# A change to a kernel

A Trainium2 kernel in raw Bass. Each change is traced through the code before it is run; then its result is given, and at the end why.

## The inputs

From the reference program:

~~~python
kernel_name = 'mk_metaformer_d2_conv_nchw256_r4_7bec02'
~~~

The reference program's inputs, by name, type and shape:

~~~text
x: float32 [16, 64, 16, 16]
L0_conv_w_qkv: float32 [768, 64]
L0_conv_w_out: float32 [64, 256]
L0_conv_b_out: float32 [64]
L0_ffn_W_gat: float32 [64, 16]
L0_ffn_att_src: float32 [4, 4]
L0_ffn_att_dst: float32 [4, 4]
L0_ffn_b_gat: float32 [16]
L0_ffn_ln_gamma: float32 [16]
L0_ffn_ln_beta: float32 [16]
L0_ffn_W1: float32 [4, 64, 128]
L0_ffn_b1: float32 [4, 128]
L0_ffn_W2: float32 [4, 128, 64]
L0_ffn_b2: float32 [4, 64]
L0_ffn_edge_index: int32 [2, 262144]
L1_conv_W_qkv: float32 [384, 64]
L1_conv_W_out: float32 [64, 128]
L1_conv_b_out: float32 [64]
L1_conv_g_norm: float32 [64]
L1_conv_g_out: float32 [64]
L1_ffn_Wg: float32 [64, 8]
L1_ffn_bg: float32 [8]
L1_ffn_W1: float32 [8, 64, 256]
L1_ffn_b1: float32 [8, 256]
L1_ffn_W2: float32 [8, 256, 64]
L1_ffn_b2: float32 [8, 64]
~~~

## The kernel

This version passes the check below. Parts that the changes do not touch are left out, as marked.

~~~python
from contextlib import ExitStack
import concourse.bass as bass
from concourse import mybir
F32 = mybir.dt.float32
BF16 = mybir.dt.bfloat16
I32 = mybir.dt.int32
ALU = mybir.AluOpType
ACT = mybir.ActivationFunctionType
X = mybir.AxisListType.X
RMAX = bass.bass_isa.ReduceOp.max
P = 128
B, C, HW = 16, 64, 256
NODES = B * HW
NT = NODES // P
QT = 8
NQ = NT // QT
QB = 4
HEADS, NE0 = 4, 4
F0 = HEADS * NE0
HID0 = 128
NE1, HID1 = 8, 256
NH1 = HID1 // P
# ... lines 23 to 39 stand in the diff
FD = 2 * HEADS
FH = FV // 2
HEAD_DIM = 32
LN_C_EPS, LN_T_EPS, LN_EPS, RMS_EPS = 1e-6, 1e-5, 1e-5, 1e-12
SLOPE = 0.2
def metaformer(nc, ins, table_s, table_d, out):
    (x, w_qkv0, w_out0, b_out0, W_gat, att_src, att_dst, b_gat, ln_gamma, ln_beta, W1_0, b1_0, W2_0, b2_0,
     edges, w_qkv1, w_out1, b_out1, g_norm, g_out, Wg, bg, W1_1, b1_1, W2_1, b2_1) = ins
    with ExitStack() as ctx:
        def sb(name, shape, dt=F32):
            return ctx.enter_context(nc.sbuf_tensor(name, shape, dt))
        sems = {}
        def sem(name):
            if name not in sems:
                sems[name] = ctx.enter_context(nc.semaphore(name))
            return sems[name]
        PS = ctx.enter_context(nc.psum_tensor("PS", [P, 8, 512], F32))
# ... lines 57 to 64 stand in the diff
        blocks = sb("blocks", [P, P])
        before = sb("before", [P, NE1, NE1])
        mhalf = sb("mhalf", [P, NT])
# ... lines 68 to 72 left out
        b1r0 = sb("b1r0", [NE0, P])
# ... lines 74 to 76 left out
        cols = sb("cols", [P, 3 * C + NE0 + NE1 * NH1])
        woT0 = cols[:, 0:2 * C].rearrange("p (g c) -> p g c", g=2)
        woT1 = cols[:, 2 * C:3 * C].rearrange("p (g c) -> p g c", g=1)
        b1c0 = cols[:, 3 * C:3 * C + NE0]
        b1c1 = cols[:, 3 * C + NE0:]
        wgat = sb("wgat", [C, FS + HEADS])
        attr = sb("attr", [C, 2, F0])
        attm = sb("attm", [C, 2, F0])
        w1_0 = sb("w1_0", [C, NE0, HID0])
        w2_0 = sb("w2_0", [HID0, NE0, C])
        b2x3 = sb("b2x3", [3 * NE1, C])
        b2s = sb("b2s", [3 * NE1, 3, C], BF16)
# ... lines 89 to 94 stand in the diff
        bo0 = sb("bo0", [P, C])
        bo1 = sb("bo1", [P, C])
        go1 = sb("go1", [P, C])
        gn1 = sb("gn1", [C, 1])
        gat_rows = sb("gat_rows", [P, 3, F0])
# ... lines 100 to 105 stand in the diff
        xst = xca[:, :].bitcast(BF16).rearrange("p (a n) -> p a n", a=2)
        nmx = sb("nmx", [P, 8, QB])
        ksum = sb("ksum", [P, 2, B])
        rks = sb("rks", [P, 2, B])
        big = sb("big", [P, 12800])
        oute = sb("oute", [P, NT, NE0, C])
        wide = oute[:, :, :, :].rearrange("p t e c -> p (t e c)")
        Ys = [wide[0:C, 4096 * k:4096 * (k + 1)].rearrange("p (g b n) -> p g b n", g=2, b=B) for k in range(2)]
        ek = big[:, 0:2048].rearrange("p (a n) -> p a n", a=2)
        ekt = big[:, 2048:4096].rearrange("p (a t n) -> p a t n", a=2, t=QT)
        ctxT = big[:, 4096:8192].rearrange("p (g b n) -> p g b n", g=2, b=B)
        T = big[:, 8192:10240].rearrange("p (g b n) -> p g b n", g=2, b=B)
        MT = big[0:C, 10240:11264].rearrange("p (b n) -> p b n", b=B)
# ... lines 119 to 129 stand in the diff
        gT = wide[0:3 * NE1, 6144:8192].bitcast(BF16)
        xs = wide[:, 0:4096].bitcast(BF16).rearrange("p (t a c) -> p t a c", t=NT, a=4)
        keys = sb("keys", [P, GC * (1 + REST)])
        rows = keys[:, GC:GC + EC]
        big2 = sb("hist_dst", [P, EC // 2])
        dhi_h = big2[:, :].bitcast(BF16)
        dlo_h = sb("dlo_h", [P, EC], BF16)
        w1_1 = keys[:, 0:NE1 * HID1]
# ... lines 138 to 166 stand in the diff
        block = ctx.enter_context(nc.Block())
        def turned(j):
# ... lines 169 to 171 left out
        def qe(u):
            return big[:, 4096 + 512 * (u % 4):4096 + 512 * (u % 4 + 1)].rearrange("p (k d) -> p k d", d=HEAD_DIM)
        def bc(ap, axis, n):
            a = ap.unsqueeze(axis)
            shape = list(a.shape)
            shape[axis] = n
            return a.broadcast_to(shape)
        def nth(it, a):
            return it * NB + (a + 1)
        def row(v, n=P):
            return v.unsqueeze(0).broadcast_to([n, v.shape[0]])
        @block.sync
        def _(sp):
# ... lines 185 to 189 left out
            for dst, src in (
# ... lines 191 to 195 left out
                (bo0[:, :], row(b_out0)),
# ... lines 197 to 199 left out
            assert n == 8
            for dst, src in (
                (wgat[:, HEADS:FS], W_gat),
                (attr[:, 0, :], row(att_src.rearrange("a b -> (a b)"), C)),
# ... lines 204 to 210 stand in the diff
                sp.dma_start(dst, src).then_inc(sem("ffn0_weights_in"), 16)
                n += 1
            assert n == 17
            for dst, src in (
                (b2x3[0:NE1, :], b2_1), (b2x3[NE1:2 * NE1, :], b2_1), (b2x3[2 * NE1:, :], b2_1),
                (wg[0:C, :], Wg), (wg[C:P, :], Wg), (bgb[:, :], row(bg)),
                (bo1[:, :], row(b_out1)), (go1[:, :], row(g_out)),
# ... lines 218 to 221 left out
            assert n == 26
            sp.wait_ge(sem("tables_made"), 1)
            sp.dma_start(table_s.rearrange("(t p) f -> p t f", p=P), tab_s[:, :, :]).then_inc(sem("tables_out"), 16)
            sp.dma_start(table_d.rearrange("(t p) f -> p t f", p=P), tab_d[:, :, :]).then_inc(sem("tables_out"), 16)
            sp.wait_ge(sem("tables_out"), 32)
            sp.dma_start(last[:, :], table_s[NODES - 1:NODES, :].broadcast_to([P, FS])).then_inc(sem("last_in"), 16)
# ... lines 228 to 239 left out
        def _(pool):
            nc.gpsimd.memset(ident[:, :], 0.0).then_inc(sem("const0"), 1)
            nc.gpsimd.memset(before[:, :, :], 1.0).then_inc(sem("const0"), 1)
            nc.gpsimd.iota(iota_i[:, :], [[1, P]], base=0, channel_multiplier=0).then_inc(sem("const0"), 1)
            nc.gpsimd.memset(zeros[:, :], 0.0).then_inc(sem("zeros_made"), 1)
            nc.gpsimd.memset(ones[:, :], 1.0).then_inc(sem("ones_made"), 1)
            nc.gpsimd.memset(pick[:, :, :], 0.0).then_inc(sem("pick_steps"), 1)
            nc.gpsimd.memset(keys[:, GC + EC:], 0.0).then_inc(sem("pad_made"), 1)
            nc.gpsimd.memset(mhalf[:, :], -0.5).then_inc(sem("zeros_made"), 1)
            pool.wait_ge(sem("const0"), 3)
# ... lines 250 to 258 left out
            def split_weights():
# ... lines 260 to 276 left out
                for k in range(4):
                    cs = slice(512 * k, 512 * (k + 1))
                    split(w1_1[:, cs], 512, [w1s[:, j, cs] for j in range(3)], rsc[:, 0, :], rsc[:, 1, :])
                    split_step(nc.gpsimd.tensor_copy(w1s[C:P, 2, cs], w1s[C:P, 0, cs]))
                nc.gpsimd.memset(rsc[:, 0, 0:1], 0.0).then_inc(sem("weights_split"), 1)
# ... lines 282 to 292 left out
            pool.wait_ge(sem("score_max"), 1)
            nc.gpsimd.partition_all_reduce(gmax[:, 1, :], gmax[:, 0, :], P, RMAX).then_inc(sem("score_all"), 1)
# ... lines 295 to 315 stand in the diff
                gathers(t, t)
            pool.wait_ge(sem("flag_made"), 1)
            left = nc.gpsimd.value_load(flagi[0:1, 0:1], min_val=0, max_val=1)
            with nc.gpsimd.If(left > 0):
                with nc.gpsimd.Fori(0, REST) as g:
                    pool.wait_ge(sem("decoded"), g + 2)
                    nc.gpsimd.sem_inc(sem("staging_seen"), 1)
                    with nc.gpsimd.Fori(0, ITERS) as t:
                        gathers((g + 1) * ITERS + t, t)
# ... lines 325 to 334 left out
        def _(act):
# ... lines 336 to 340 left out
            nc.scalar.copy(wkvT0[:, :], PS[0:C, 4, :]).then_inc(sem("weights_made"), 1)
            nc.scalar.copy(wqkvT1[:, :], PS[0:C, 5, 0:384]).then_inc(sem("weights_made"), 1)
            nc.scalar.copy(cols[:, 0:3 * C], PS[:, 6, 0:3 * C]).then_inc(sem("weights_made"), 1)
            nc.scalar.copy(cols[:, 3 * C:], PS[:, 6, 3 * C:3 * C + NE0 + NE1 * NH1]).then_inc(sem("weights_made"), 1)
# ... lines 345 to 368 left out
            def second_half(L, u):
# ... lines 370 to 372 left out
                nc.scalar.copy(ekt[:, u % 2, 4:8, :], PS[:, 5, :].rearrange("p (t n) -> p t n", n=P))\
                    .then_inc(sem(f"{L}_ekt_a"), 1)
            channel_major("ln0")
            pixel_softmax("c0", 2)
            for h in range(2):
                act.wait_ge(sem("c0_mmade"), h + 1)
                nc.scalar.copy(MT[:, 8 * h:8 * (h + 1), :], PS[0:C, 6 + h, :].rearrange("p (b n) -> p b n", n=C))\
# ... lines 380 to 384 left out
            def edge_exps(it, a):
                act.wait_ge(sem("edge_scores"), nth(it, a))
                act.wait_ge(sem("const0"), 3)
                nc.scalar.activation(val[:, a % 2, :, F0:FV], es[:, a % 2, 2, :, :], ACT.Exp)\
                    .then_inc(sem("edge_exps"), 1)
# ... lines 390 to 403 stand in the diff
            with nc.scalar.If(left > 0):
                with nc.scalar.Fori(0, REST) as g:
                    with nc.scalar.Fori(0, ITERS) as t:
                        for a in range(NB):
                            edge_exps((g + 1) * ITERS + t, a)
            act.wait_ge(sem("gate_in0"), 1)
            nc.scalar.activation(sc[:, 2, :, 0:NE0], sc[:, 1, :, 0:NE0], ACT.Exp).then_inc(sem("gate_exp0"), 1)
            channel_major("ln2", gn1[:, 0:1])
            for u in range(8):
# ... lines 413 to 415 left out
                nc.scalar.copy(qc[:, 512 * u:512 * (u + 1)], PS[:, 2 + u % 2, :]).then_inc(sem("qc_made"), 1)
            pixel_softmax("c1", 1)
            def copy_out(k):
                act.wait_ge(sem("x3_turned"), k + 1)
                nc.scalar.copy(ob[0:C, 512 * k:512 * (k + 1)], PS[0:C, k % 2, :]).then_inc(sem("x3_made"), 1)
            for k in range(8):
                copy_out(k)
                for a in range(2):
                    act.wait_ge(sem("xs_turned"), 2 * k + a + 1)
                    nc.scalar.copy(xst[:, a, 512 * k:512 * (k + 1)], turned(2 * k + a)).then_inc(sem("xst_made"), 1)
            act.wait_ge(sem("gate_in1"), 1)
            nc.scalar.activation(sc[:, 2, :, :], sc[:, 1, :, :], ACT.Exp).then_inc(sem("gate_exp1"), 1)
            for k in range(4):
                act.wait_ge(sem("g_turned"), k + 1)
                nc.scalar.copy(gT[:, 1024 * k:1024 * (k + 1)], gates_turned(k)).then_inc(sem("gT_made"), 1)
# ... lines 431 to 438 left out
        def _(pe):
            mm, tr = nc.tensor.matmul, nc.tensor.transpose
# ... lines 441 to 461 left out
            tr(PS[:, 6, 3 * C + NE0:3 * C + NE0 + n1], b1r1[:, :], ident[0:n1, 0:n1]).then_inc(sem("weights_turned"), 1)
# ... lines 463 to 529 left out
            for h in range(2):
                for g in range(2):
                    ins = mm(PS[0:C, 6 + h, :], wq0[:, g, :], T[:, g, 8 * h:8 * (h + 1), :].rearrange("p b n -> p (b n)"),
# ... lines 533 to 535 left out
            for q in range(NQ):
                for i in range(QT):
                    t = QT * q + i
                    ins = mm(PS[:, q, C * i:C * (i + 1)], xc[:, P * t:P * (t + 1)], MT[:, t // 2, :], start=True, stop=True)
# ... lines 540 to 543 left out
            W24 = FS + HEADS
            for t in range(NT):
                ins = mm(PS[:, t // 16, W24 * (t % 16):W24 * (t % 16 + 1)], xc[:, P * t:P * (t + 1)], wgat[:, :],
                         start=True, stop=True)
# ... lines 548 to 553 stand in the diff
            mm(PS[:, 2, 0:LO], zeros[:, 0:P], zeros[:, 0:LO], start=True, stop=False).then_inc(sem("sums_cleared"), 1)
            for name in ["prod_used"] * 2 + ["hist_used"] * HB:
                mm(PS[:, 7, 0:P], zeros[:, 0:P], zeros[:, 0:P], start=True, stop=True).then_inc(sem(name), 1)
            def scatter(it, a):
                pe.wait_ge(sem("prod_made"), nth(it, a))
                pe.wait_ge(sem("const0"), 3)
                for j in range(EB):
                    for k in range(2):
# ... lines 562 to 596 stand in the diff
                with nc.tensor.Fori(0, REST) as g:
                    with nc.tensor.Fori(0, ITERS) as t:
                        for a in range(NB):
                            scatter((g + 1) * ITERS + t, a)
            for k in range(2):
                mm(PS[:, k, 0:FH * LO], zeros[:, 0:P], zeros[:, :], start=False, stop=True)
            mm(PS[:, 2, 0:LO], zeros[:, 0:P], zeros[:, 0:LO], start=False, stop=True)\
                .then_inc(sem("sums_made"), 1)
            channel_major("ln2", lambda: None)
            for u in range(8 + 1):
                if u < 8:
# ... lines 608 to 610 left out
                    for i in range(4):
                        t = 4 * u + i
                        ins = mm(PS[:, u % 2, P * i:P * (i + 1)], xc[:, P * t:P * (t + 1)], wqkvT1[:, 0:P],
# ... lines 614 to 700 left out
        def _(dve):
            V = nc.vector
            steps = [0]
            def then(ins):
                steps[0] += 1
                ins.then_inc(sem("dve_steps"), 1)
                dve.wait_ge(sem("dve_steps"), steps[0])
# ... lines 708 to 712 left out
            then(ins)
            dve.wait_ge(sem("const0"), 3)
            then(V.tensor_copy(iota[:, :], iota_i[:, :]))
# ... lines 716 to 738 stand in the diff
                ki, hi_i, lo_i = deci[:, 0, :], deci[:, 1, :], deci[:, 2, :]
                yield V.tensor_scalar(dec[:, 1, :], k0, 0.5, None, ALU.is_gt)
                yield V.tensor_scalar(ki, k0, -1.0, 0.0, ALU.add, ALU.max)
                yield V.tensor_scalar(idx_s[:, :], ki, 12, None, ALU.logical_shift_right)
                yield V.tensor_scalar(idx_d[:, :], ki, NODES - 1, None, ALU.bitwise_and)
                yield V.tensor_scalar(hi_i, idx_d[:, :], P - 1, None, ALU.bitwise_and)
                yield V.tensor_scalar(lo_i, idx_d[:, :], 7, None, ALU.logical_shift_right)
                yield V.scalar_tensor_tensor(out=k, in0=hi_i, scalar=1.0, in1=dec[:, 1, :], op0=ALU.add, op1=ALU.mult)
                yield V.tensor_scalar(dhi[:, :], k, -1.0, None, ALU.add)
                yield V.tensor_copy(dlo[:, :], lo_i)
            DECODE_STEPS = 8
            def edges_ready():
                V.tensor_reduce(flagf[:, 0:1], rows, X, ALU.max).then_inc(sem("rest_max"), 1)
# ... lines 752 to 794 left out
            def pixel_attention(L, G, yscale, between=lambda u: None):
# ... lines 796 to 817 left out
                if G == 1:
                    then(V.tensor_scalar(rks[:, 0, :], rks[:, 0, :], HEAD_DIM ** -0.5, None, ALU.mult))
                for c in range(NQ * G + 1):
                    if c < NQ * G:
                        g, q = c // NQ, c % NQ
                        dve.wait_ge(sem(f"{L}_cmade"), c + 1)
                        V.tensor_tensor(ctxT[:, g, QB * q:QB * (q + 1), :],
                                        PS[:, 6 + c % 2, :].rearrange("p (b n) -> p b n", n=P), bc(blocks[:, :], 1, QB),
                                        ALU.mult).then_inc(sem(f"{L}_ctx"), 1)
                    if c >= 1:
                        g, q = (c - 1) // NQ, (c - 1) % NQ
                        dve.wait_ge(sem(f"{L}_tmade"), c)
                        V.tensor_tensor(T[:, g, QB * q:QB * (q + 1), :],
                                        PS[:, 4 + (c - 1) % 2, 0:QB * C].rearrange("p (b n) -> p b n", n=C),
                                        bc(rks[:, g, QB * q:QB * (q + 1)], 2, C), ALU.mult).then_inc(sem(f"{L}_t"), 1)
            def between0(u):
# ... lines 834 to 840 stand in the diff
            dve.wait_ge(sem("conv_weights_in"), 128)
            then(V.tensor_tensor(xt[:, :, :], xt[:, :, :], bc(bo0[:, :], 1, NT), ALU.add))
            def add_attention(q):
                dve.wait_ge(sem("c0_out"), q + 1)
                T8 = slice(QT * q, QT * (q + 1))
                then(V.tensor_tensor(xt[:, T8, :], xt[:, T8, :], PS[:, q, :].rearrange("p (t c) -> p t c", c=C), ALU.add))
            dve.wait_ge(sem("ffn0_weights_in"), 144)
            then(V.tensor_tensor(attm[:, :, :], attr[:, :, :], bc(wgat[:, HEADS:FS], 1, 2), ALU.mult))
            for k, c in ((0, 0), (1, FS)):
# ... lines 850 to 855 stand in the diff
                src = PS[:, k, 0:16 * W24].rearrange("p (t f) -> p t f", f=W24)
                V.tensor_copy(tab_s[:, 16 * k:16 * (k + 1), :], src[:, :, 0:FS]).then_inc(sem("tables_read"), 1)
                V.tensor_copy(tab_d[:, 16 * k:16 * (k + 1), 0:HEADS], src[:, :, FS:W24]).then_inc(sem("tables_read"), 1)
            dve.wait_ge(sem("tables_read"), 4)
            V.tensor_reduce(gmax[:, 0, :], tab_s[:, :, 0:HEADS].rearrange("p t h -> p h t"), X, ALU.max)\
                .then_inc(sem("score_max"), 1)
            dve.wait_ge(sem("score_all"), 1)
            then(V.tensor_tensor(nod[:, 4, :, :], tab_d[:, :, 0:HEADS], bc(gmax[:, 1, :], 1, NT), ALU.add))
            V.scalar_tensor_tensor(out=tab_d[:, :, HEADS:FD], in0=nod[:, 4, :, :], scalar=SLOPE, in1=nod[:, 4, :, :],
                                   op0=ALU.mult, op1=ALU.max).then_inc(sem("tables_made"), 1)
# ... lines 866 to 868 left out
            ad, guard = tab_d[:, :, 0:HEADS], tab_d[:, :, HEADS:FD]
            for k in range(2):
                if k:
                    dve.wait_ge(sem("last_in"), 16)
                a = tab_s[:, :, 0:HEADS] if k == 0 else bc(last[:, 0:HEADS], 1, NT)
# ... lines 874 to 878 left out
                    else:
                        ins.then_inc(sem("node_scores"), 1)
# ... lines 881 to 886 stand in the diff
                    n[0] += 1
                    ins.then_inc(sem("dve_edge"), 1)
# ... lines 889 to 911 stand in the diff
                                         ALU.is_equal))
                    step(V.tensor_tensor(one_lo[:, b, :, :], bc(dlo[:, bass.ds(c0, EB)], 2, LO),
                                         bc(iota[:, 0:LO], 1, EB), ALU.is_equal))
# ... lines 915 to 927 stand in the diff
            with V.If(left > 0):
                with V.Fori(0, REST) as g:
                    for n, ins in enumerate(decode(GC + g * GC)):
# ... lines 931 to 935 left out
                    V.sem_inc(sem("decode_seen"), 1)
                    with V.Fori(0, ITERS) as t:
                        edge_block((g + 1) * ITERS + t, t, False)
            dve.wait_ge(sem("node_exps"), 2)
            h_self, h_last = tab_s[:, :, HEADS:FS], last[:, HEADS:FS]
            def by_head(ap):
                return ap.rearrange("p t (h e) -> p t h e", e=NE0)
# ... lines 943 to 967 left out
            V.tensor_scalar(red[:, 2, :], red[:, 0, :], 1.0 / F0, LN_EPS, ALU.mult, ALU.add).then_inc(sem("gat_var"), 1)
# ... lines 969 to 974 left out
            def gates(n, N, s1, s2, parts=False):
# ... lines 976 to 982 left out
                then(V.tensor_reduce(sc[:, 3, :, 0:N], over, X, ALU.add))
                then(V.tensor_reduce(red[:, 4, :], s, X, ALU.max))
                V.tensor_tensor(sc[:, 1, :, 0:N], s, bc(red[:, 4, :], 2, N), ALU.subtract).then_inc(sem(f"gate_in{n}"), 1)
                dve.wait_ge(sem(f"gate_exp{n}"), 1)
                then(V.scalar_tensor_tensor(out=sc[:, 2, :, 0:N], in0=sc[:, 3, :, 0:N], scalar=1.5,
                                            in1=sc[:, 2, :, 0:N], op0=ALU.is_lt, op1=ALU.mult))
                then(V.tensor_reduce(red[:, 5, :], sc[:, 2, :, 0:N], X, ALU.add))
                then(V.reciprocal(red[:, 6, :], red[:, 5, :]))
                g = sc[:, 3, :, 0:N]
                then(V.tensor_tensor(g, sc[:, 2, :, 0:N], bc(red[:, 6, :], 2, N), ALU.mult))
                if parts:
                    then(V.tensor_copy(gparts[:, :, 0, :], g))
                    then(V.tensor_tensor(sc[:, 1, :, :], g, gparts[:, :, 0, :], ALU.subtract))
                    then(V.tensor_copy(gparts[:, :, 1, :], sc[:, 1, :, :]))
                    V.tensor_tensor(gparts[:, :, 2, :], sc[:, 1, :, :], gparts[:, :, 1, :], ALU.subtract)\
                        .then_inc(sem("gates1"), 1)
# ... lines 999 to 1005 stand in the diff
                T8 = slice(QT * q, QT * (q + 1))
                then(V.tensor_tensor(xt[:, T8, :], xt[:, T8, :], sq[:, T8, :], ALU.add))
            dve.wait_ge(sem("layer1_weights_in"), 144)
            then(V.tensor_scalar(gn1[:, :], gn1[:, :], float(C) ** 0.5, None, ALU.mult))
            then(V.tensor_scalar(go1[:, :], go1[:, :], float(C) ** 0.5, None, ALU.mult))
# ... lines 1011 to 1016 left out
            for u in range(8):
# ... lines 1018 to 1022 left out
                V.tensor_tensor(qe(u), src, bc(red[:, 4, 0:16], 2, HEAD_DIM), ALU.subtract).then_inc(sem("q_shifted"), 1)
# ... lines 1024 to 1026 left out
                V.tensor_tensor(qe(u), qe(u), bc(red[:, 6, 0:16], 2, HEAD_DIM), ALU.mult).then_inc(sem("q_soft"), 1)
# ... lines 1028 to 1043 left out
            for q in range(NQ):
# ... lines 1045 to 1050 left out
                V.tensor_tensor(xs[:, T8, 3, :], sq[:, T8, :], xs[:, T8, 1, :], ALU.subtract).then_inc(sem("xs_made"), 1)
# ... lines 1052 to 1055 left out
            def last_sum(n):
                dve.wait_ge(sem("h1_used"), NE1 * NH1 * (n + 1))
                y = ob[0:C, 512 * n:512 * (n + 1)]
                V.tensor_tensor(y, y, PS[0:C, 5 + n % 2, :], ALU.add).then_inc(sem("y_made"), 1)
            for m in range(8 * NE1 * NH1):
# ... lines 1061 to 1063 left out
                V.tensor_tensor(h, h, PS[:, 3 + (m // NH1) % 2, :], ALU.mult).then_inc(sem("h1_gated"), 1)
# ... lines 1065 to 1075 left out
def kernel(**inputs):
# ... lines 1077 to 1086 left out
    table_s = nc.dram_tensor("table_s_dram", (NODES, FS), F32, kind="Internal").ap()
    table_d = nc.dram_tensor("table_d_dram", (NODES, FD), F32, kind="Internal").ap()
# ... lines 1089 to 1091 left out
~~~

## The check

Each version is built for the chip and then run in the instruction-level simulator with its race detector on. The run must end, and the outputs must be finite and agree with the reference within bounds. A version can fail by a data race, a semaphore race, a deadlock, NaN or inf, wrong values, a read of memory that it has not written, or a refusal by the build. The simulator fills memory that was never written with NaN and refuses most reads of bytes that still belong to an earlier tile. The race detector takes semaphore waits and drains, with what follows from them, as order. Queue order serves between TensorE's matmuls and transposes, except in the row-tile case below; on another engine it does not order a compute instruction's write after an earlier compute instruction's read, whatever the distance. It also counts as data races, when nothing orders them, two engines on one PSUM bank and 32-partition quadrant, reads included; two matmuls from different row tiles of one tiling mode into one bank and quadrant; and two Pool instructions in which different Q7 cores both read or both write the same 16 partitions, the cores being counted from each operand's start partition. A wait on an engine's compute instruction covers its earlier compute instructions. Most reads of SBUF or PSUM bytes last written under another tensor's name are refused, padding included.

## Change 1, to the kernel above

~~~diff
--- before.py
+++ after.py
@@ -23,17 +23,22 @@
 RING = 8
 NEDGE = 262144
 EC = NEDGE // P
-SEGS, ROUNDS, TOP = 2, 12, 8
-SEG = EC // SEGS
-GC = SEGS * ROUNDS * TOP
-EB = 6
-NB = 4
+TOP = 8
+ROUNDS = (2,) * 8 + (1,) * 5
+GC = sum(ROUNDS) * TOP
+EB = 7
+NB = 6
 ITC = NB * EB
+RB = 3
 ITERS = GC // ITC
 REST = -(-EC // GC)
 HC = 16
-HB = EC // HC // ITERS // NB
-XT0 = NODES // ITERS
+HB = 5
+HI = NB * HB
+HP = EC // HC - ITERS * HI
+XT0 = 512
+G0 = NODES // XT0 // ITERS
+OT = XT0 // P
 LO = NODES // P
 FV = F0 + HEADS
 FS = HEADS + F0
@@ -57,8 +62,9 @@
         ident = sb("ident", [P, P])
         ident_b = sb("ident_b", [P, P], BF16)
         zeros = sb("zeros", [P, FH * LO])
-        ones = sb("ones", [1, P])
-        b2row = sb("b2row", [1, NE0 * C])
+        ones = sb("ones", [3, P], BF16)
+        b2row = sb("b2row", [3, NE0 * C])
+        b2bias = sb("b2bias", [3, NE0 * C], BF16)
         iota_i = sb("iota_i", [P, P], I32)
         iota = sb("iota", [P, P])
         iota_h = sb("iota_h", [P, P, HC], BF16)
@@ -89,6 +95,8 @@
         pick = sb("pick", [3 * NE1, NE1, P], BF16)
         wg_s = sb("wg_s", [P, 3, NE1], BF16)
         rsc = sb("rsc", [P, 2, 512])
+        b2rest = rsc[0:3, 0, 0:NE0 * C]
+        b2parts = rsc[0:3, 1, 0:NE0 * C * 3 // 2].bitcast(BF16).rearrange("p (k n) -> p k n", k=3)
         gparts = sb("gparts", [P, NT, 3, NE1], BF16)
         wg = sb("wg", [P, NE1])
         bgb = sb("bgb", [P, NE1])
@@ -100,6 +108,7 @@
         xt = sb("xt", [P, NT, C])
         xn = sb("xn", [P, NT, C])
         sq = sb("sq", [P, NT, C])
+        num = sb("num", [P, 2, NT, FV])
         red = sb("red", [P, 8, NT])
         xca = sb("xca", [P, NODES])
         xc = xca[0:C, :]
@@ -119,11 +128,12 @@
         qc = wide[:, 0:4096]
         prod = big[:, 0:2 * EB * FV * LO].rearrange("p (a j f l) -> p a j f l", a=2, j=EB, f=FV)
         hoff = 2 * EB * FV * LO
-        hw, hl = P * HC // 2, LO * HC // 2
-        hist_hi = [big[:, hoff + (hw + hl) * a:hoff + (hw + hl) * a + hw].bitcast(BF16)
-                   .rearrange("p (h c) -> p h c", c=HC) for a in range(HB)]
-        hist_lo = [big[:, hoff + (hw + hl) * a + hw:hoff + (hw + hl) * (a + 1)].bitcast(BF16)
-                   .rearrange("p (h c) -> p h c", c=HC) for a in range(HB)]
+        hw = (P + LO) * HC // 2
+        free = [big[:, hoff + hw * k:hoff + hw * (k + 1)] for k in range(3)]
+        free += [sq[:, :, :].rearrange("p t c -> p (t c)")[:, 0:hw], num[:, :, :, :].rearrange("p a t f -> p (a t f)")]
+        assert len(free) == HB
+        hist = [f.bitcast(BF16).rearrange("p (h c) -> p h c", c=HC) for f in free]
+        hist_hi, hist_lo = [h[:, 0:P, :] for h in hist], [h[:, P:, :] for h in hist]
         ring = big[:, 0:RING * 512].rearrange("p (k n) -> p k n", n=512)
         ob = big[:, 4096:8192]
         w1s = big[:, 9216:12288].bitcast(BF16).rearrange("p (a n) -> p a n", a=3)
@@ -138,29 +148,27 @@
         w2_1 = big2[:, :].rearrange("p (e k n) -> p e k n", e=NE1, k=NH1)
         ebi = big[:, 8192:12288].bitcast(I32).rearrange("p (a n) -> p a n", a=2)
         live, key2 = wide[:, 2 * EC:3 * EC], wide[:, 3 * EC:]
-        m8 = sb("m8", [P, SEGS, TOP])
         dec = sb("dec", [P, 2, GC])
         deci = sb("deci", [P, 3, GC], I32)
         idx_s = sb("idx_s", [P, GC], I32)
         idx_d = sb("idx_d", [P, GC], I32)
         dhi = sb("dhi", [P, GC])
         dlo = sb("dlo", [P, GC])
-        stage_s = sb("stage_s", [P, ITC], I32)
-        stage_d = sb("stage_d", [P, ITC], I32)
+        stage_s = sb("stage_s", [P, RB, EB], I32)
+        stage_d = sb("stage_d", [P, RB, EB], I32)
         flagf = sb("flagf", [P, 2])
         flagi = sb("flagi", [P, 1], I32)
         tab_s = sb("tab_s", [P, NT, FS])
         tab_d = sb("tab_d", [P, NT, FD])
         gmax = sb("gmax", [P, 2, HEADS])
         last = sb("last", [P, FS])
-        gs = sb("gs", [P, NB, EB, FS])
-        gd = sb("gd", [P, NB, EB, FD])
+        gs = sb("gs", [P, RB, EB, FS])
+        gd = sb("gd", [P, RB, EB, FD])
         es = sb("es", [P, 2, 3, EB, HEADS])
         val = sb("val", [P, 2, EB, FV])
         one_hi = sb("one_hi", [P, 2, EB, P])
         one_lo = sb("one_lo", [P, 2, EB, LO])
         nod = sb("nod", [P, 6, NT, HEADS])
-        num = sb("num", [P, 2, NT, FV])
         cnt = sb("cnt", [P, NT])
         sc = sb("sc", [P, 4, NT, NE1])
         hid0 = xn[:, 0:XT0 * NE0 // C, :].rearrange("p t c -> p (t c)").rearrange("p (e n) -> p e n", e=NE0)
@@ -204,7 +212,7 @@
                 (attr[:, 1, :], row(att_dst.rearrange("a b -> (a b)"), C)),
                 (w1_0[:, :, :], W1_0.rearrange("e c n -> c e n")),
                 (w2_0[:, :, :], W2_0.rearrange("e n c -> n e c")),
-                (b2row[:, :], row(b2_0.rearrange("e c -> (e c)"), 1)),
+                (b2row[:, :], row(b2_0.rearrange("e c -> (e c)"), 3)),
                 (gat_rows[:, 0, :], row(b_gat)), (gat_rows[:, 1, :], row(ln_gamma)),
                 (gat_rows[:, 2, :], row(ln_beta)),
             ):
@@ -295,21 +303,18 @@
             def gathers(it, t):
                 for a in range(NB):
                     pool.wait_ge(sem("rows_used"), nth(it, a))
-                    c0 = t * ITC + a * EB
-                    nc.gpsimd.tensor_copy(stage_s[:, a * EB:(a + 1) * EB], idx_s[:, bass.ds(c0, EB)])\
-                        .then_inc(sem("staged"), 1)
-                    nc.gpsimd.tensor_copy(stage_d[:, a * EB:(a + 1) * EB], idx_d[:, bass.ds(c0, EB)])\
-                        .then_inc(sem("staged"), 1)
+                    c0, r = t * ITC + a * EB, a % RB
+                    nc.gpsimd.tensor_copy(stage_s[:, r, :], idx_s[:, bass.ds(c0, EB)]).then_inc(sem("staged"), 1)
+                    nc.gpsimd.tensor_copy(stage_d[:, r, :], idx_d[:, bass.ds(c0, EB)]).then_inc(sem("staged"), 1)
                     pool.wait_ge(sem("staged"), it * (2 * NB) + (2 * a + 2))
                     nc.gpsimd.sem_inc(sem("staging_seen"), 1)
                     for j in range(EB):
-                        c = a * EB + j
                         nc.gpsimd.indirect_dma_start(
-                            gs[:, a, j, :], None, table_s,
-                            bass.IndirectOffsetOnAxis(stage_s[:, c:c + 1], axis=0)).then_inc(sem(f"rows_in{a}"), 16)
+                            gs[:, r, j, :], None, table_s,
+                            bass.IndirectOffsetOnAxis(stage_s[:, r, j:j + 1], axis=0)).then_inc(sem(f"rows_in{r}"), 16)
                         nc.gpsimd.indirect_dma_start(
-                            gd[:, a, j, :], None, table_d,
-                            bass.IndirectOffsetOnAxis(stage_d[:, c:c + 1], axis=0)).then_inc(sem(f"rows_in{a}"), 16)
+                            gd[:, r, j, :], None, table_d,
+                            bass.IndirectOffsetOnAxis(stage_d[:, r, j:j + 1], axis=0)).then_inc(sem(f"rows_in{r}"), 16)
             pool.wait_ge(sem("tables_out"), 32)
             pool.wait_ge(sem("decoded"), 1)
             with nc.gpsimd.Fori(0, ITERS) as t:
@@ -390,14 +395,15 @@
             with nc.scalar.Fori(0, ITERS) as t:
                 for a in range(NB):
                     edge_exps(t, a)
-                    for e in range(2 * a, 2 * a + 2) if a < 2 else ():
-                        act.wait_ge(sem("h0_made"), t * NE0 + (e + 1))
+                    g, part = a * G0 // NB, a % (NB // G0)
+                    for e in range(2 * part, 2 * part + 2) if part < 2 else ():
+                        act.wait_ge(sem("h0_made"), t * (NE0 * G0) + (NE0 * g + e + 1))
                         act.wait_ge(sem("const0"), 3)
                         nc.scalar.activation(hid0[:, e, :], PS[:, 3 + e % 2, 0:XT0], ACT.Gelu,
                                              bias=b1c0[:, e:e + 1]).then_inc(sem("h0_gelu"), 1)
-                    for i in range(2 * a - 4, 2 * a - 2) if a >= 2 else ():
-                        act.wait_ge(sem("o0_made"), t * (XT0 // P) + (i + 1))
-                        nc.scalar.copy(wide[:, bass.ds(t * (XT0 * 2) + i * (NE0 * C), NE0 * C)],
+                    for i in range(OT) if part == 2 else ():
+                        act.wait_ge(sem("o0_made"), t * (OT * G0) + (OT * g + i + 1))
+                        nc.scalar.copy(wide[:, bass.ds(t * (XT0 * 2 * G0) + (g * OT + i) * (NE0 * C), NE0 * C)],
                                        PS[:, 5 + i % 2, 0:NE0 * C]).then_inc(sem("oute_made"), 1)
             act.wait_ge(sem("flag_made"), 1)
             left = nc.scalar.value_load(flagi[0:1, 0:1], min_val=0, max_val=1)
@@ -548,6 +554,7 @@
             ins.then_inc(sem("tables_turned"), 1)
             pe.wait_ge(sem("ffn0_weights_in"), 144)
             pe.wait_ge(sem("ones_made"), 1)
+            pe.wait_ge(sem("bias0_made"), 1)
             pe.wait_ge(sem("tables_read"), 4)
             for k in range(2):
                 mm(PS[:, k, 0:FH * LO], zeros[:, 0:P], zeros[:, :], start=True, stop=False)
@@ -562,35 +569,42 @@
                         ins = mm(PS[:, k, 0:FH * LO], one_hi[:, a % 2, j, :], prod[:, a % 2, j, FH * k:FH * (k + 1), :],
                                  start=False, stop=False, skip_group_check=True)
                 ins.then_inc(sem("prod_used"), 1)
-            def histogram(it, a):
-                for h in range(HB):
-                    pe.wait_ge(sem("hist_made"), it * (2 * HB * NB) + 2 * (a * HB + h + 1))
-                    pe.wait_ge(sem("const0"), 3)
-                    for c in range(HC):
-                        ins = mm(PS[:, 2, 0:LO], hist_hi[h][:, :, c], hist_lo[h][:, :, c],
-                                 start=False, stop=False, skip_group_check=True)
-                    ins.then_inc(sem("hist_used"), 1)
+            def histogram(it, k):
+                h = (k + HP) % HB
+                pe.wait_ge(sem("hist_made"), it * (2 * HI) + 2 * (k + HP + 1))
+                pe.wait_ge(sem("const0"), 3)
+                for c in range(HC):
+                    ins = mm(PS[:, 2, 0:LO], hist_hi[h][:, :, c], hist_lo[h][:, :, c],
+                             start=False, stop=False, skip_group_check=True)
+                ins.then_inc(sem("hist_used"), 1)
+            def hidden0(t, g, e):
+                if e >= 2 or g >= 1:
+                    pe.wait_ge(sem("h0_gelu"), t * (NE0 * G0) + (NE0 * g + e - 1))
+                    nc.tensor.sem_inc(sem("h0_room"), 1)
+                mm(PS[:, 3 + e % 2, 0:XT0], w1_0[:, e, :], xc[:, bass.ds(t * (XT0 * G0) + g * XT0, XT0)],
+                   start=True, stop=True).then_inc(sem("h0_made"), 1)
+            def second0(t, g, i):
+                pe.wait_ge(sem("h0_gelu"), t * (NE0 * G0) + NE0 * (g + 1))
+                if i >= 2 or g >= 1:
+                    pe.wait_ge(sem("oute_made"), t * (OT * G0) + (OT * g + i - 1))
+                mm(PS[:, 5 + i % 2, 0:NE0 * C], ones[:, :], b2bias[:, :], start=True, stop=False, skip_group_check=True)
+                for e in range(NE0):
+                    ins = mm(PS[:, 5 + i % 2, C * e:C * (e + 1)], hid0[:, e, P * i:P * (i + 1)], w2_0[:, e, :],
+                             start=False, stop=(e == NE0 - 1), skip_group_check=True)
+                ins.then_inc(sem("o0_made"), 1)
+            for k in range(-HP, 0):
+                histogram(0, k)
             with nc.tensor.Fori(0, ITERS) as t:
                 for a in range(NB):
-                    for e in range(2 * a, 2 * a + 2) if a < 2 else ():
-                        if e >= 2:
-                            pe.wait_ge(sem("h0_gelu"), t * NE0 + (e - 1))
-                            nc.tensor.sem_inc(sem("h0_room"), 1)
-                        mm(PS[:, 3 + e % 2, 0:XT0], w1_0[:, e, :], xc[:, bass.ds(t * XT0, XT0)],
-                           start=True, stop=True).then_inc(sem("h0_made"), 1)
-                    for i in range(2 * a - 4, 2 * a - 2) if a >= 2 else ():
-                        pe.wait_ge(sem("h0_gelu"), t * NE0 + NE0)
-                        if i >= 2:
-                            pe.wait_ge(sem("oute_made"), t * (XT0 // P) + (i - 1))
-                        mm(PS[:, 5 + i % 2, 0:NE0 * C], ones[:, :], b2row[:, :], start=True, stop=False,
-                           skip_group_check=True)
-                        for e in range(NE0):
-                            ins = mm(PS[:, 5 + i % 2, C * e:C * (e + 1)], hid0[:, e, P * i:P * (i + 1)], w2_0[:, e, :],
-                                     start=False, stop=(e == NE0 - 1), skip_group_check=True)
-                        ins.then_inc(sem("o0_made"), 1)
-                    histogram(t, a)
+                    g, part = a * G0 // NB, a % (NB // G0)
+                    for n in range(2):
+                        hidden0(t, g, 2 * part + n) if part < 2 else second0(t, g, n)
+                    for k in range(HB):
+                        histogram(t, a * HB + k)
                     scatter(t, a)
-                pe.wait_ge(sem("oute_made"), t * (XT0 // P) + XT0 // P)
+                    for n in range(2, OT) if part == 2 else ():
+                        second0(t, g, n)
+                pe.wait_ge(sem("oute_made"), t * (OT * G0) + OT * G0)
             pe.wait_ge(sem("flag_made"), 1)
             left = nc.tensor.value_load(flagi[0:1, 0:1], min_val=0, max_val=1)
             with nc.tensor.If(left > 0):
@@ -716,23 +730,20 @@
             V.tensor_copy(iota_h[:, :, :], bc(iota[:, :], 2, HC)).then_inc(sem("iota_made"), 1)
             dve.wait_ge(sem("ident_made"), 1)
             V.tensor_copy(ident_b[:, :], ident[:, :]).then_inc(sem("ident_b_made"), 1)
-            for a in range(NB):
+            for a in range(RB):
                 V.memset(gs[:, a, :, :], 0.0).then_inc(sem("rows_used"), 1)
-            tops = [0, 0]
             def compact(r):
                 if r == 0:
                     dve.wait_ge(sem("pad_made"), 1)
-                for s in range(SEGS):
-                    V.max(m8[:, s, :], rows[:, SEG * s:SEG * (s + 1)]).then_inc(sem("top_found"), 1)
-                dve.wait_ge(sem("top_found"), SEGS * (r + 1))
-                c = r * SEGS * TOP
-                V.tensor_copy(keys[:, c:c + SEGS * TOP], m8[:, :, :].rearrange("p s k -> p (s k)"))\
-                    .then_inc(sem("top_kept"), 1)
-                for s in range(SEGS):
-                    seg = rows[:, SEG * s:SEG * (s + 1)]
-                    V.match_replace(seg, m8[:, s, :], seg, 0.0).then_inc(sem("top_removed"), 1)
-                dve.wait_ge(sem("top_kept"), r + 1)
-                dve.wait_ge(sem("top_removed"), SEGS * (r + 1))
+                S, first = ROUNDS[r], sum(ROUNDS[:r])
+                segs = [rows[:, EC // S * k:EC // S * (k + 1)] for k in range(S)]
+                tops = [keys[:, TOP * (first + k):TOP * (first + k + 1)] for k in range(S)]
+                for k in range(S):
+                    V.max(tops[k], segs[k]).then_inc(sem("top_found"), 1)
+                dve.wait_ge(sem("top_found"), first + S)
+                for k in range(S):
+                    V.match_replace(segs[k], tops[k], segs[k], 0.0).then_inc(sem("top_removed"), 1)
+                dve.wait_ge(sem("top_removed"), first + S)
             def decode(col):
                 k0 = keys[:, bass.ds(col, GC)]
                 k = dec[:, 0, :]
@@ -834,7 +845,7 @@
                 if u == 8:
                     histogram_indices()
                 else:
-                    for r in range(ROUNDS * u // 8, ROUNDS * (u + 1) // 8):
+                    for r in range(len(ROUNDS) * u // 8, len(ROUNDS) * (u + 1) // 8):
                         compact(r)
             pixel_attention("c0", 2, None, between0)
             edges_ready()
@@ -850,6 +861,17 @@
                 V.tensor_reduce(wgat[:, c:c + HEADS], attm[:, k, :].rearrange("p (h e) -> p h e", e=NE0), X, ALU.add)\
                     .then_inc(sem("wgat_made"), 1)
             layer_norm("ln1", LN_T_EPS, add_attention)
+            then(V.tensor_copy(b2parts[:, 0, :], b2row[:, :]))
+            then(V.tensor_tensor(b2rest, b2row[:, :], b2parts[:, 0, :], ALU.subtract))
+            then(V.tensor_copy(b2parts[:, 1, :], b2rest))
+            then(V.tensor_tensor(b2parts[:, 2, :], b2rest, b2parts[:, 1, :], ALU.subtract))
+            then(V.tensor_scalar(b2bias[:, :], b2parts[:, 0, :], ident[0:3, 0:1], None, ALU.mult))
+            for k in range(1, 3):
+                ins = V.scalar_tensor_tensor(out=b2bias[:, :], in0=b2parts[:, k, :], scalar=ident[0:3, k:k + 1],
+                                             in1=b2bias[:, :], op0=ALU.mult, op1=ALU.add)
+                if k == 1:
+                    then(ins)
+            ins.then_inc(sem("bias0_made"), 1)
             dve.wait_ge(sem("tables_turned"), 1)
             W24 = FS + HEADS
             for k in range(2):
@@ -881,6 +903,14 @@
                 dve.wait_ge(sem("node_scores"), k + 1)
             dve.wait_ge(sem("sums_cleared"), 1)
             EDGE_STEPS = 4 * NB
+            def one_hots(t, k):
+                h = (k + HP) % HB
+                dve.wait_ge(sem("hist_used"), t * HI + (k + HP + 1))
+                c = t * (HI * HC) + (k + HP) * HC
+                V.tensor_tensor(hist_hi[h], bc(dhi_h[:, bass.ds(c, HC)], 1, P), iota_h[:, :, :],
+                                ALU.is_equal).then_inc(sem("hist_made"), 1)
+                V.tensor_tensor(hist_lo[h], bc(dlo_h[:, bass.ds(c, HC)], 1, LO), iota_h[:, 0:LO, :],
+                                ALU.is_equal).then_inc(sem("hist_made"), 1)
             def edge_block(it, t, with_hist):
                 n = [0]
                 def step(ins):
@@ -889,23 +919,18 @@
                 def settle():
                     dve.wait_ge(sem("dve_edge"), it * EDGE_STEPS + n[0])
                 for a in range(NB):
-                    b = a % 2
-                    dve.wait_ge(sem(f"rows_in{a}"), it * (32 * EB) + 32 * EB)
+                    b, r = a % 2, a % RB
+                    dve.wait_ge(sem(f"rows_in{r}"), it * (32 * EB * NB // RB) + 32 * EB * (a // RB + 1))
                     dve.wait_ge(sem("const0"), 3)
                     e1, e2, e3 = (es[:, b, k, :, :] for k in range(3))
-                    step(V.tensor_tensor(e1, gs[:, a, :, 0:HEADS], gd[:, a, :, 0:HEADS], ALU.add))
+                    step(V.tensor_tensor(e1, gs[:, r, :, 0:HEADS], gd[:, r, :, 0:HEADS], ALU.add))
                     settle()
                     step(V.scalar_tensor_tensor(out=e2, in0=e1, scalar=SLOPE, in1=e1, op0=ALU.mult, op1=ALU.max))
                     settle()
-                    V.tensor_tensor(e3, e2, gd[:, a, :, HEADS:FD], ALU.subtract).then_inc(sem("edge_scores"), 1)
+                    V.tensor_tensor(e3, e2, gd[:, r, :, HEADS:FD], ALU.subtract).then_inc(sem("edge_scores"), 1)
                     if with_hist:
-                        for h in range(HB):
-                            dve.wait_ge(sem("hist_used"), it * (HB * NB) + (a * HB + h + 1))
-                            c = t * (NB * HB * HC) + (a * HB + h) * HC
-                            V.tensor_tensor(hist_hi[h], bc(dhi_h[:, bass.ds(c, HC)], 1, P), iota_h[:, :, :],
-                                            ALU.is_equal).then_inc(sem("hist_made"), 1)
-                            V.tensor_tensor(hist_lo[h], bc(dlo_h[:, bass.ds(c, HC)], 1, LO), iota_h[:, 0:LO, :],
-                                            ALU.is_equal).then_inc(sem("hist_made"), 1)
+                        for k in range(HB):
+                            one_hots(t, a * HB + k)
                     dve.wait_ge(sem("prod_used"), nth(it, a))
                     c0 = t * ITC + a * EB
                     step(V.tensor_tensor(one_hi[:, b, :, :], bc(dhi[:, bass.ds(c0, EB)], 2, P), bc(iota[:, :], 1, EB),
@@ -915,13 +940,15 @@
                     dve.wait_ge(sem("edge_exps"), nth(it, a))
                     v = val[:, b, :, :]
                     V.tensor_tensor(v[:, :, 0:F0].rearrange("p j (h e) -> p j h e", e=NE0),
-                                    gs[:, a, :, HEADS:FS].rearrange("p j (h e) -> p j h e", e=NE0),
+                                    gs[:, r, :, HEADS:FS].rearrange("p j (h e) -> p j h e", e=NE0),
                                     bc(v[:, :, F0:FV], 3, NE0), ALU.mult).then_inc(sem("rows_used"), 1)
                     settle()
-                    dve.wait_ge(sem("rows_used"), nth(it, a) + NB)
+                    dve.wait_ge(sem("rows_used"), nth(it, a) + RB)
                     V.tensor_tensor(prod[:, b, :, :, :], bc(one_lo[:, b, :, :], 2, FV), bc(v, 3, LO), ALU.mult)\
                         .then_inc(sem("prod_made"), 1)
                 assert n[0] == EDGE_STEPS
+            for k in range(-HP, 0):
+                one_hots(0, k)
             with V.Fori(0, ITERS) as t:
                 edge_block(t, t, True)
             left = V.value_load(flagi[0:1, 0:1], min_val=0, max_val=1)
@@ -999,7 +1026,7 @@
             dve.wait_ge(sem("before_made"), 1)
             gate_tmp = num[:, :, :, :].rearrange("p a t f -> p (a t f)")
             gates(0, NE0, gate_tmp[:, 0:512], gate_tmp[:, 512:1024])
-            dve.wait_ge(sem("oute_made"), ITERS * XT0 // P)
+            dve.wait_ge(sem("oute_made"), NT)
             then(V.tensor_tensor(oute[:, :, :, :], oute[:, :, :, :], bc(sc[:, 3, :, 0:NE0], 3, C), ALU.mult))
             then(V.tensor_reduce(sq[:, :, :], oute[:, :, :, :].rearrange("p t e c -> p t c e"), X, ALU.add))
             def add_experts(q):
~~~

### Trace

1. Hunks in order.
   - Constants: ROUNDS sums to 21, so GC = 168. EB = 7, NB = 6, ITC = 42, RB = 3, ITERS = 4, REST = 13. HB = 5, HI = 30, HP = 8, XT0 = 512, G0 = 2, OT = 4.
   - `ones` becomes [3,P] BF16, `b2row` [3,256], and `b2bias` is new. `b2rest` and `b2parts` lie in `rsc`.
   - `num` is declared earlier. The histogram buffers move to three pieces of `big`, plus `sq` and `num`.
   - `m8` goes. `stage_s`, `stage_d`, `gs` and `gd` get 3 slots.
   - The `b2row` load takes 3 rows.
   - Pool `gathers` uses r = a % 3 and `rows_in{r}`.
   - ACT: new gelu and copy schedule.
   - PE: `bias0_made` wait, `hidden0`, `second0`, and a histogram running ahead by 8.
   - DVE: RB memsets, `compact`, bias split, `one_hots`, `edge_block`, `oute_made` wait at NT.

2. Sizes. `prod` takes 2·7·20·32 = 8960 columns. `hw` = 160·16/2 = 1280, and 8960 + 3·1280 = 12800, exactly `big`. `sq` has 2048 columns and `num` 2·32·20 = 1280, so both hold `hw`. As bf16 each piece is 2560 = 160·16. Growth in bytes: keys +192, nine GC columns −864, m8 −64, stages −24, gs/gd −336, es/val +256, one-hots +1280, ones −256, b2bias +512. The sum is +696, which is small; the full total cannot be formed.

3. Does `compact` cover and stay in bounds? 13·u//8 for u = 0..8 gives 0,1,3,4,6,8,9,11,13, so each round runs once and round 0 meets `pad_made`. Rounds 0–7 write 16 columns each (0..127), rounds 8–12 write 8 each (128..167). `rows` starts at 168. `match_replace` runs after `top_found >= first + S`: 2 in round 0, 17 in round 8, 21 in round 12. The next `max` runs after `top_removed` at the same count. The removed `top_kept` wait belonged to a removed copy. Leftover keys remain in `rows` for the REST path: decode reads up to 168 + 13·168 = 2352, the width of `keys`, and the pad memset fills 2216..2351. Closed.

4. Bias. `b2row` is waited at 144. Every step up to k = 1 goes through `then`. `b2parts` uses 384 fp32 columns as 768 bf16 = 3·256. Identity column 0 leaves the high part on row 0, and k = 1, 2 add the other parts on rows 1 and 2, so each row holds one exact bf16 part. The last instruction increments `bias0_made`, on which PE waits. `ones.T @ b2bias` with K = 3 adds three parts into fp32 PSUM, and both operands are bf16. The Trainium skill allows a [P,1] scalar at its own dtype; all SBUF inputs start at partition 0. Could Pool's `split` use `rsc` at this time? Its printed part splits `w1_1`, which lies over `keys`, needed until the edge loops end. Its call site is left out.

5. Gather ring. Three memsets give `rows_used` = 3. Group 0 waits 1, group 2 waits 3, group 3 waits 4. The fourth increment is DVE's last read of slot 0, after `rows_in0`, so the staging slot is also free. At t = 3, a = 5 Pool waits 24 = 3 + 21, met by group 20, the same slot. Each group adds 14·16 = 224. DVE waits it·448 + 224·(a//3 + 1): 224 for a = 0, 448 for a = 3, 1792 at the end. The next group on that semaphore is issued only after DVE passed the earlier wait, so increments do not mix. The wait `nth + RB` counts 3 memsets and this group's own increment: 4 for group 0. REST keeps the same formulas up to 56·448 = 25088. Closed.

6. Histogram. Put m = 30t + k + 8; slot m % 5 agrees because 30 is divisible by 5. The prologue covers m = 0..7, t = 0 continues from 8, and the last is 90 + 29 + 8 = 127, columns 2032..2047. DVE waits `hist_used >= m + 1`. With 5 dummy increments, m = 5 needs 6, which is PE's m = 0. PE waits 2(m + 1): 2 first, 256 last. PE's prologue stands before its loop, and its only other wait, `const0` at 3, was met long before, so DVE's prologue drains. Closed.

7. Even NB keeps a % 2 continuous. `prod_used` is waited at 1, 2, 3…, with 2 dummies, so group 2 needs scatter 0. Steps per group are e1, e2, one_hi, one_lo: 4, matching 24. ACT's write to `val` for group a follows `edge_scores`, which covers DVE's earlier `prod` read of group a−2.

8. Expert work. a = 0..2 gives g = 0, a = 3..5 gives g = 1; parts are 0, 1, 2. `hidden0` item n = 4g + e waits for gelu count 8t + n − 1: n = 2 needs 1, n = 4 needs 3, n = 7 needs 6, the previous user of the same bank 3 or 4. For n = 0, 1 at t ≥ 1 the loop-end `oute_made >= 8t + 8` closes it. Banks 5 and 6 do the same: g = 1, i = 0 waits 8t + 3. Can ACT overwrite `hid0` for g = 1 while `second0` of g = 0 reads it? ACT waits `h0_made` 5, a matmul issued after those reads. The Trainium skill says matmuls complete in program order. Output offsets end at 3·2048 + 7·256 + 256 = 8192, and NT = 32 copies.

9. Cycle at a = 2? ACT does `edge_exps(t,2)` before its four copies. PE runs second0 0 and 1, the histograms, scatter, then 2 and 3. Scatter needs only that `edge_exps` and DVE's group 2. Items 2 and 3 need copies 0 and 1, which ACT can perform. DVE group 3 waits for ACT after these copies, and none of them needs group 3. At a = 3, hidden items wait on gelus already issued. No cycle.

10. Aliases `sq` and `num`. DVE's first hist write follows `sums_cleared`, which PE issues after `bias0_made` and `tables_read`, thus after ln1. After the loop, can DVE write `num` while PE reads m = 124 from slot 4? The last DVE waits are `hist_used` 128 (m ≤ 122) and `prod_used` 24 (through group 21), which do not cover m = 124. `sums_made` would cover it, but the wait for it and the first writes of `num` after `node_exps` are in the lines left out. No printed line shows the race. The printed write to `sq` comes after the gates, far behind reads of the PSUM sums.

11. Forecast. Counts, slots, banks and bounds agree on the first, middle and last trips. The riskiest new access is the histogram in `num`; on entry `sums_cleared` and `hist_used` close it, on exit an unseen position of `sums_made` decides. Next is the three-slot ring, closed by `rows_used`. No printed line gives a failure, so a pass is the likelier outcome.

Verdict before the run: it passes the check (chance of passing: 76 in 100).

### Result

The version passed the check.

## Why change 1 passed

A near version failed with a data race:

~~~text
RaceCondition: Single-core race (core 0)
READ(big) without proper synchronization with prior op WRITE(big) which is DVE instruction #221, but this READ is only synchronized with DVE instructions through #216.
Prior Instruction I-4483 : DVE TensorTensor out=[dt.bfloat16@big_set+19968:[[25600, 128], [1, 512]]] in=[dt.bfloat16@dlo_h_set:R[DVE_tmp_4484][[2048, 128], [0, 32], [1, 16]], dt.bfloat16@iota_h_set:[[2048, 128], [1, 512]]] op=AluOpType.is_equal  update:S[hist_made]++1
[cut]
~~~

From that version to this one (the hunks that bear on the fault; 8 others are left out):

~~~diff
--- before.py
+++ after.py
@@ -28,12 +28,16 @@
 GC = sum(ROUNDS) * TOP
 EB = 7
-NB = 3
+NB = 6
 ITC = NB * EB
+RB = 3
 ITERS = GC // ITC
 REST = -(-EC // GC)
 HC = 16
-HI = EC // HC // ITERS
-HB = HI // NB
-XT0 = NODES // ITERS
+HB = 5
+HI = NB * HB
+HP = EC // HC - ITERS * HI
+XT0 = 512
+G0 = NODES // XT0 // ITERS
+OT = XT0 // P
 LO = NODES // P
 FV = F0 + HEADS
@@ -568,6 +570,7 @@
                                  start=False, stop=False, skip_group_check=True)
                 ins.then_inc(sem("prod_used"), 1)
-            def histogram(it, k, h):
-                pe.wait_ge(sem("hist_made"), it * (2 * HI) + 2 * (k + 1))
+            def histogram(it, k):
+                h = (k + HP) % HB
+                pe.wait_ge(sem("hist_made"), it * (2 * HI) + 2 * (k + HP + 1))
                 pe.wait_ge(sem("const0"), 3)
                 for c in range(HC):
@@ -590,19 +593,17 @@
                              start=False, stop=(e == NE0 - 1), skip_group_check=True)
                 ins.then_inc(sem("o0_made"), 1)
+            for k in range(-HP, 0):
+                histogram(0, k)
             with nc.tensor.Fori(0, ITERS) as t:
-                k = 0
                 for a in range(NB):
+                    g, part = a * G0 // NB, a % (NB // G0)
                     for n in range(2):
-                        hidden0(t, 2 * a + n) if a < 2 else second0(t, n)
-                    for h in range(HB):
-                        histogram(t, k, h)
-                        k += 1
+                        hidden0(t, g, 2 * part + n) if part < 2 else second0(t, g, n)
+                    for k in range(HB):
+                        histogram(t, a * HB + k)
                     scatter(t, a)
-                    if a == 0:
-                        histogram(t, k, 0)
-                        k += 1
-                for n in range(2, XT0 // P):
-                    second0(t, n)
-                pe.wait_ge(sem("oute_made"), t * (XT0 // P) + XT0 // P)
+                    for n in range(2, OT) if part == 2 else ():
+                        second0(t, g, n)
+                pe.wait_ge(sem("oute_made"), t * (OT * G0) + OT * G0)
             pe.wait_ge(sem("flag_made"), 1)
             left = nc.tensor.value_load(flagi[0:1, 0:1], min_val=0, max_val=1)
@@ -903,7 +904,8 @@
             dve.wait_ge(sem("sums_cleared"), 1)
             EDGE_STEPS = 4 * NB
-            def one_hots(it, t, k, h):
-                dve.wait_ge(sem("hist_used"), it * HI + (k + 1))
-                c = t * (HI * HC) + k * HC
+            def one_hots(t, k):
+                h = (k + HP) % HB
+                dve.wait_ge(sem("hist_used"), t * HI + (k + HP + 1))
+                c = t * (HI * HC) + (k + HP) * HC
                 V.tensor_tensor(hist_hi[h], bc(dhi_h[:, bass.ds(c, HC)], 1, P), iota_h[:, :, :],
                                 ALU.is_equal).then_inc(sem("hist_made"), 1)
@@ -918,17 +920,16 @@
                     dve.wait_ge(sem("dve_edge"), it * EDGE_STEPS + n[0])
                 for a in range(NB):
-                    b = a % 2
-                    dve.wait_ge(sem(f"rows_in{a}"), it * (32 * EB) + 32 * EB)
+                    b, r = a % 2, a % RB
+                    dve.wait_ge(sem(f"rows_in{r}"), it * (32 * EB * NB // RB) + 32 * EB * (a // RB + 1))
                     dve.wait_ge(sem("const0"), 3)
                     e1, e2, e3 = (es[:, b, k, :, :] for k in range(3))
-                    step(V.tensor_tensor(e1, gs[:, a, :, 0:HEADS], gd[:, a, :, 0:HEADS], ALU.add))
+                    step(V.tensor_tensor(e1, gs[:, r, :, 0:HEADS], gd[:, r, :, 0:HEADS], ALU.add))
                     settle()
                     step(V.scalar_tensor_tensor(out=e2, in0=e1, scalar=SLOPE, in1=e1, op0=ALU.mult, op1=ALU.max))
                     settle()
-                    V.tensor_tensor(e3, e2, gd[:, a, :, HEADS:FD], ALU.subtract).then_inc(sem("edge_scores"), 1)
+                    V.tensor_tensor(e3, e2, gd[:, r, :, HEADS:FD], ALU.subtract).then_inc(sem("edge_scores"), 1)
                     if with_hist:
-                        for h in range(HB):
-                            one_hots(it, t, k[0], h)
-                            k[0] += 1
+                        for k in range(HB):
+                            one_hots(t, a * HB + k)
                     dve.wait_ge(sem("prod_used"), nth(it, a))
                     c0 = t * ITC + a * EB
@@ -940,14 +941,13 @@
                     v = val[:, b, :, :]
                     V.tensor_tensor(v[:, :, 0:F0].rearrange("p j (h e) -> p j h e", e=NE0),
-                                    gs[:, a, :, HEADS:FS].rearrange("p j (h e) -> p j h e", e=NE0),
+                                    gs[:, r, :, HEADS:FS].rearrange("p j (h e) -> p j h e", e=NE0),
                                     bc(v[:, :, F0:FV], 3, NE0), ALU.mult).then_inc(sem("rows_used"), 1)
                     settle()
-                    dve.wait_ge(sem("rows_used"), nth(it, a) + NB)
+                    dve.wait_ge(sem("rows_used"), nth(it, a) + RB)
                     V.tensor_tensor(prod[:, b, :, :, :], bc(one_lo[:, b, :, :], 2, FV), bc(v, 3, LO), ALU.mult)\
                         .then_inc(sem("prod_made"), 1)
-                    if with_hist and a == 0:
-                        one_hots(it, t, k[0], 0)
-                        k[0] += 1
-                assert n[0] == EDGE_STEPS and k[0] in (0, HI)
+                assert n[0] == EDGE_STEPS
+            for k in range(-HP, 0):
+                one_hots(0, k)
             with V.Fori(0, ITERS) as t:
                 edge_block(t, t, True)
~~~

The easiest place to break is reuse of the five histogram buffers. DVE waits for `hist_used` at m + 1, where m = 30t + k + 8. With five dummy increments this proves only that PE has read the histograms through m − 5. It is enough only if the last user of the buffer was m − 5 or an earlier one, and `h = (k + HP) % HB` ensures this across trips because HI = 30 is a multiple of 5.

The near version had HB = 5 and HI = 16. It put an extra `one_hots(it, t, k[0], 0)` after group 0. So k = 5 used buffer 0, and group 1 began with k = 6 in buffer 0 again. That write waited for `hist_used` 7, which covers histograms 0 and 1, while 11 was needed for k = 5.

The message names a write of 512 bf16 at offset 19968 = 17920 + 2048, the `hist_lo` part of buffer 0. The reader is not printed. Likely it is PE's histogram k = 5: after that pair's last write come e1, e2, e3, the high part and the low part, five instructions, as from #216 to #221.

The deciding rule, that a write over bytes another engine reads needs a wait covering that reader, comes from the check and the message. The passing run shows nothing about a chip.

The trace in hindsight. Step 6 decided it: it numbered histograms by m, found that slot m % 5 holds because 30 is divisible by 5, and matched m = 5 with count 6, PE's m = 0. Recounted: last DVE wait 128, last PE wait 256, last m 127. Two doubts rested on left-out lines. Step 10 left open whether `num` is written before PE has read m = 124; step 4 left open where Pool's `split` uses `rsc`. The pass shows that the race detector found neither unordered. Step 2's growth of 696 bytes also fitted, though its full total could not be formed.

To carry over. When a ring of buffers is filled across groups or loop trips and its wait counts one use per buffer, check that the index advances by one at every use, including extra uses and the loop edge, so that the count covers the buffer's last reader.
